# A change to a kernel

A Trainium2 kernel in raw Bass. Each change is traced through the code before it is run; then its result is given, and at the end why.

## The inputs

From the reference program:

~~~python
kernel_name = 'mk_sandwich_d2_jaxref_r8_311a29'
~~~

The reference program's inputs, by name, type and shape:

~~~text
L0_attn_x: float32 [1, 1024, 512]
L0_attn_Wq: float32 [512, 512]
L0_attn_Wkv: float32 [512, 256]
L0_attn_Wo: float32 [512, 512]
L0_attn_bo: float32 [512]
L0_ffn_gate_t: int32 [1792, 512]
L0_ffn_up_t: int32 [1792, 512]
L0_ffn_down_t: int32 [512, 1792]
L0_ffn_gate_s: float32 [1792]
L0_ffn_up_s: float32 [1792]
L0_ffn_down_s: float32 [512]
L1_ffn_gate_w: float32 [1376, 512]
L1_ffn_up_w: float32 [1376, 512]
L1_ffn_down_w: float32 [512, 1376]
L1_ffn_gate_a: float32 [16, 512]
L1_ffn_gate_b: float32 [1376, 16]
L1_ffn_up_a: float32 [16, 512]
L1_ffn_up_b: float32 [1376, 16]
L1_ffn_down_a: float32 [16, 1376]
L1_ffn_down_b: float32 [512, 16]
~~~

## The kernel

This version passes the check below. Parts that the changes do not touch are left out, as marked.

~~~python
from contextlib import ExitStack
import concourse.bass as bass
from concourse import mybir
P = 128
T, D = 1024, 512
# ... lines 6 to 14 stand in the diff
NEG = -1.0e30
LN_EPS = 1.0e-5
FF0, FF1, RANK = 1792, 1376, 16
N0, N1 = FF0 // P, -(-FF1 // P)
TAIL = FF1 - (N1 - 1) * P
FF1P = N1 * P
# ... lines 21 to 24 left out
CH, SUB = T // 2, 4
F32, F16, BF16, I32 = mybir.dt.float32, mybir.dt.float16, mybir.dt.bfloat16, mybir.dt.int32
ALU = mybir.AluOpType
ACT = mybir.ActivationFunctionType
def row_tile(pos):
# ... lines 30 to 42 stand in the diff
    def later(self, instruction):
        self.n = self.n + 1
        instruction.then_inc(self.sem, 1)
# ... lines 46 to 50 left out
def build(nc, x_in, Wq, Wkv, Wo, bo, gate_t, up_t, down_t, gate_s, up_s, down_s,
          gate_w, up_w, down_w, gate_a, gate_b, up_a, up_b, down_a, down_b, dft, power, inverse, out):
    with ExitStack() as ctx:
        def sb(name, shape, dt=F32):
            return ctx.enter_context(nc.sbuf_tensor(name, shape, dt))
        def sem(name):
            return ctx.enter_context(nc.semaphore(name))
        def dram(name, shape, dt=F32):
            return nc.dram_tensor(name, shape, dt, kind="Internal").ap()
        ARENA = 202.5
        arena = sb("arena", [P, int(ARENA * 256)])
        def room(kib, shape, dt=F32):
            n = 1
            for k in shape:
                n *= k
            words = -(-n * (4 if dt in (F32, I32) else 2) // 4)
            start = int(kib * 256)
            assert start + words <= ARENA * 256
            v = arena[:, start:start + words]
            v = v if dt == F32 else v.bitcast(dt)
            names = "abcd"[:len(shape)]
            if len(shape) > 1:
                v = v.rearrange("p (" + " ".join(names) + ") -> p " + " ".join(names),
# ... lines 74 to 87 stand in the diff
        recb = room(180, [T])
        ctxn = room(184, [T])
        vall = room(188, [NT, G, HD])
        junk = room(192, [REP, D], BF16)
        vcur = room(196, [NT, 32])
        strip = room(197, [D], BF16)
        wq = room(80, [ND, D])
        wkv = room(88, [ND, 2 * G * HD])
        wk = room(92, [ND, P])
        xnt = room(96, [ND, T])
        xn = room(152, [NT, D])
        prep_p = room(96, [2, 2, D])
        prep_n = room(104, [2, 4, D], F16)
# ... lines 101 to 112 left out
        xt = room(123, [2, 2, ND, CH], F16)
# ... lines 114 to 117 left out
        sqp = room(160, [2, ND, CH], F16)
        wt = room(168, [2, ND, CH], F16)
        nat = room(180.25, [SUB, 2, D], F16)
        hid = room(188.25, [2, 2, CH], F16)
        hs = room(192.25, [2, CH])
        sg = room(196.25, [2, CH])
        expc = room(176, [2, D])
        picked = room(200.25, [D + 2])
# ... lines 126 to 133 stand in the diff
        stats = sb("stats", [P, NT, 6])
        mv = sb("mv", [P, NT, 2])
# ... lines 136 to 144 stand in the diff
        def s_bank(g, u):
            if isinstance(g, int) and EARLY_UNITS <= UNITS * g + u < AHEAD_UNITS:
                return ps[:, (UNITS * g + u) % 4, :]
            return ps[:, u % 2, :]
        st_bank = lambda n: ps[:, 2 + 2 * (n % 2):4 + 2 * (n % 2), :]
        o_bank = ps[:, 6:8, :]
        o_flat = o_bank.rearrange("p b n -> p (b n)")
        x_loaded = [sem("x_loaded0"), sem("x_loaded1")]
        wkv_loaded, wq_loaded, wo_loaded = sem("wkv_loaded"), sem("wq_loaded"), sem("wo_loaded")
        ident_ready, ident_zero = sem("ident_ready"), sem("ident_zero")
        strip_ready = sem("strip_ready")
        dve_passed, pool_passed, sp_passed = sem("dve_passed"), sem("pool_passed"), sem("sp_passed")
        dve_chain, late_chain, pool_chain = sem("dve_chain"), sem("late_chain"), sem("pool_chain")
# ... lines 158 to 164 stand in the diff
        m3_ready, mt_ready, mt_stored, m_loaded = sem("m3_ready"), sem("mt_ready"), sem("mt_stored"), sem("m_loaded")
        st_ready, p_ready, masked, pv_done, vcur_ready = sem("st_ready"), sem("p_ready"), sem("masked"), sem("pv_done"), sem("vcur_ready")
# ... lines 167 to 170 left out
        def rsqrt(link, n):
            v, r = var[:, 0:n], rstd[:, 0:n]
            link(nc.vector.tensor_scalar(r.bitcast(I32), v.bitcast(I32), -0.5, float(0x5F3759DF), ALU.mult, ALU.add))
            for _ in range(3):
# ... lines 175 to 189 left out
        lora_clear, lora_split, lora_stacked = sem("lora_clear"), sem("lora_split"), sem("lora_stacked")
        lora_w_loaded = [sem(f"lora_w_loaded{i}") for i in range(4)]
        lora_in, lora_ready, lora_taken = sem("lora_in"), sem("lora_ready"), sem("lora_taken")
# ... lines 193 to 233 left out
        NB = 2 * N1 + ND
        A_AT = (0, D, 2 * D)
        NA = 2 * D + FF1
# ... lines 237 to 239 left out
        lora_at = room(51.5, [NA], BF16)
        lora_bs = room(56.5, [NB, P], BF16)
        lora_bt = room(63, [NB, P], BF16)
# ... lines 243 to 254 left out
        def height(m, n):
            return TAIL if m < 2 and n == N1 - 1 else P
# ... lines 257 to 260 left out
        def sp_lora(sp):
            full = (N1 - 1) * P
            for m, b in enumerate((gate_b, up_b)):
                sp.dma_start(lora_b[:, m * N1:(m + 1) * N1 - 1, :], b[0:full, :].rearrange("(n p) r -> p n r", p=P)).then_inc(lora_in, 16)
                sp.dma_start(lora_b[0:TAIL, (m + 1) * N1 - 1, :], b[full:FF1, :]).then_inc(lora_in, 16)
            sp.dma_start(lora_b[:, 2 * N1:NB, :], down_b.rearrange("(n p) r -> p n r", p=P)).then_inc(lora_in, 16)
            for at, a in zip(A_AT, (gate_a, up_a, down_a)):
                sp.dma_start(lora_a[0:RANK, at:at + a.shape[1]], a).then_inc(lora_in, 16)
# ... lines 269 to 275 stand in the diff
                return w[m][n * P:n * P + height(m, n), :]
            return w[2][n * P:(n + 1) * P, j * (FF1 // 4):(j + 1) * (FF1 // 4)]
# ... lines 278 to 297 left out
        def sp_rest(sp):
# ... lines 299 to 334 left out
            sp.wait_ge(prep_stored[0], 16 * (N1 // 2 + 1))
            sp.wait_ge(prep_stored[1], 16 * (N1 // 2))
            for piece in range(2):
                sp.dma_start_transpose(w1g[:, piece], w1n_d[piece]).then_inc(w1_loaded[0], 16)
            sp.wait_ge(prodp_ready, 4)
            for piece in range(2):
                sp.dma_start_transpose(w1u[:, piece], w1n_d[2 + piece]).then_inc(w1_loaded[1], 16)
            transposes(sp, 4, xt[:, 1])
            sp.wait_ge(gu_ready, 2 * N0)
            for piece in range(2):
                sp.dma_start_transpose(w1d[:, piece], w1dn_d[piece]).then_inc(w1_loaded[2], 16)
# ... lines 346 to 389 left out
        def pieces(dve, link, use, v):
# ... lines 391 to 395 left out
            for i in range(SUB):
                nc.vector.tensor_tensor(nat[:, i, 1, :], v[:, i, :], nat[:, i, 0, :], ALU.subtract).then_inc(nat_ready, 1)
            dve.wait_ge(nat_ready, SUB * (use + 1))
        def exponent(link, to, of, least):
            link(nc.vector.tensor_scalar(to.bitcast(I32), of.bitcast(I32), EXPONENT, None, ALU.bitwise_and))
            link(nc.vector.tensor_scalar(to, to, least, None, ALU.max))
        def inverse_of(link, to, of, shift):
            link(nc.vector.tensor_scalar(to.bitcast(I32), of.bitcast(I32), -1.0, float((254 + shift) << 23), ALU.mult, ALU.add))
# ... lines 404 to 410 stand in the diff
            link(nc.vector.tensor_copy(ap[0], a))
            link.later(nc.vector.tensor_tensor(r, b, p[:, :, slots[0][0], :], ALU.subtract))
            link(nc.vector.tensor_tensor(ar, a, ap[0], ALU.subtract))
            link.later(nc.vector.tensor_copy(p[:, :, slots[1][0], :], r))
            link(nc.vector.tensor_copy(ap[1], ar))
            link.later(nc.vector.tensor_tensor(p[:, :, slots[2][0], :], r, p[:, :, slots[1][0], :], ALU.subtract))
            for piece in range(2):
                for t in slots[piece][1:]:
# ... lines 419 to 424 stand in the diff
            exponent(link, ex0[:, 1, :], sc0[:, 1, :], 2.0 ** -40)
            inverse_of(link, ex0[:, 2, :], ex0[:, 0, :], 0)
            inverse_of(link, ex0[:, 3, :], ex0[:, 1, :], 0)
# ... lines 428 to 436 left out
        def prepare_hidden(dve, link):
            link(nc.vector.memset(e1[:, :, :], 1.0))
            def tile(ht, b, h, use):
# ... lines 440 to 450 left out
                for m in range(2):
                    nc.vector.scalar_tensor_tensor(out=prep_n[0:h, b, 2 * m + 1, :], in0=p[:, m, :], scalar=ie1[0:h, m, :],
                                                   in1=prep_n[0:h, b, 2 * m, :], op0=ALU.mult, op1=ALU.subtract).then_inc(prep_done, 1)
# ... lines 454 to 459 left out
            dve.wait_ge(prep_done, 2 * N1)
# ... lines 461 to 480 left out
        def scaled_pieces(dve, link, v, e, ie, high, low, done, stored):
# ... lines 482 to 487 left out
            nc.vector.scalar_tensor_tensor(out=low, in0=v, scalar=ie, in1=high, op0=ALU.mult, op1=ALU.subtract).then_inc(done, 1)
# ... lines 489 to 513 left out
        def spectra(dve, link, c):
            dve.wait_ge(wf_taken, 4 * (c + 1))
            dve.wait_ge(sqp_ready, 4 * (c + 1))
            half = ND // 2
            for j in range(half):
# ... lines 519 to 531 left out
                else:
                    nc.vector.tensor_tensor(prod[c][2 * j], t[:, 0, :], t[:, 1, :], ALU.add).then_inc(prod_ready, 1)
                    nc.vector.tensor_tensor(prod[c][2 * j + 1], t[:, 2, :], t[:, 3, :], ALU.subtract).then_inc(prod_ready, 1)
# ... lines 535 to 575 left out
        def lora_bank(k):
            return 6 + k % 2 if k < LORA_LATE[0] else 4 + (k - LORA_LATE[0]) % 4
        def lora_load(act, k):
            src = lora_tile((gate_w, up_w, down_w), *lora_jobs[k])
            act.dma_start(lora_w[0:src.shape[0], k % 4, 0:src.shape[1]], src).then_inc(lora_w_loaded[k % 4], 16)
# ... lines 581 to 586 left out
        def lora_take(act, k):
            m, n, _ = lora_jobs[k]
            h, w = (height(m, n), D) if m < 2 else (P, FF1 // 4)
            act.wait_ge(lora_ready, k + 1)
            if k >= 4:
                act.wait_ge(lora_stored[k % 4], 16 * (k // 4))
            nc.scalar.copy(lora_out[0:h, k % 4, 0:w], ps[0:h, lora_bank(k), 0:w]).then_inc(lora_taken, 1)
# ... lines 594 to 600 left out
        def spectrum(act, c, ft):
            k = 4 * c + ft
            act.wait_ge(f_ready, k + 1)
            nc.scalar.activation(spec[c][:, ft, :], ps[:, bank("rows", c, ft), :], ACT.Copy, scale=1.0 / (XS * TS)).then_inc(f_taken, 1)
            if k >= 2:
                act.wait_ge(sqp_ready, k - 1)
            nc.scalar.activation(sq[c][:, k % 2, :], ps[:, bank("rows", c, ft), :], ACT.Square, scale=1.0 / (4 * XS * TS)).then_inc(sq_ready, 1)
# ... lines 608 to 610 left out
            nc.scalar.copy(sqp[:, 0, ft, :], sq[c][:, k % 2, :]).then_inc(sqh_ready, 1)
        def lag_terms(act, c, i):
# ... lines 613 to 619 left out
            nc.scalar.activation(expc[:, i % 2, :], corr[c][:, i, 0:D], ACT.Exp, bias=ntop[:, 0:1]).then_inc(e_ready, 1)
        act_chain = sem("act_chain")
        def act_rest(act):
# ... lines 623 to 627 left out
            def first_spectrum():
                act.wait_ge(prep_stored[0], 16 * (N1 // 2 + 1))
                act.wait_ge(prep_stored[1], 16 * (N1 // 2))
# ... lines 631 to 640 left out
        def weight_spectrum(act, c):
            for ft in range(ND):
# ... lines 643 to 645 left out
                nc.scalar.activation(wspec[:, ft, :], ps[:, bank("spectrum", c, ft), :], ACT.Copy, scale=16.0 / TS).then_inc(wf_taken, 1)
        def product_high(act, c):
            act.wait_ge(c_ready, SUB * (c + 1))
            for k in range(4):
                act.wait_ge(prod_ready, 4 * c + k + 1)
                ft = (k // 2) + 2 * (k % 2)
                nc.scalar.copy(sqp[:, 0, ft, :], prod[c][k]).then_inc(prodh_ready, 1)
# ... lines 653 to 666 left out
        def act_ffn(act, base, tiles, gate_scale, up_scale, tail, before, q, inserts={}):
            def tile(ht, h, first):
# ... lines 669 to 674 left out
                nc.scalar.activation(sg[0:h, b, :], ps[0:h, 2 * b, :], ACT.Silu, scale=gsc[0:h, :]).then_inc(sg_ready, 1)
                nc.scalar.activation(u_sb[0:h, b, :], ps[0:h, 2 * b + 1, :], ACT.Copy, scale=usc[0:h, :]).then_inc(gu_free, 1)
            def high(ht, h, first):
                n = base + ht
                act.wait_ge(hs_ready, n + 1)
                if not first:
                    act.wait_ge(down_done, n - 1 - before)
                elif before:
                    act.wait_ge(y_ready, SUB * q)
                nc.scalar.copy(hid[0:h, 0, n % 2, :], hs[0:h, n % 2, :]).then_inc(hi_ready, 1)
# ... lines 685 to 712 left out
        def power_low(pool, c):
            for ft in range(ND):
                pool.wait_ge(sqh_ready, 4 * c + ft + 1)
                nc.gpsimd.tensor_tensor(sqp[:, 1, ft, :], sq[c][:, ft % 2, :], sqp[:, 0, ft, :], ALU.subtract).then_inc(sqp_ready, 1)
        def product_low(pool, c):
            for k in range(4):
                pool.wait_ge(prodh_ready, 4 * c + k + 1)
                ft = (k // 2) + 2 * (k % 2)
                nc.gpsimd.tensor_tensor(sqp[:, 1, ft, :], prod[c][k], sqp[:, 0, ft, :], ALU.subtract).then_inc(prodp_ready, 1)
        def pool_ffn(pool, base, tiles, tail, inserts={}):
# ... lines 723 to 730 left out
            def low(ht, h, first):
                n = base + ht
                pool.wait_ge(hi_ready, n + 1)
                nc.gpsimd.tensor_tensor(hid[0:h, 1, n % 2, :], hs[0:h, n % 2, :], hid[0:h, 0, n % 2, :], ALU.subtract).then_inc(hid_ready, 1)
# ... lines 735 to 748 left out
        def lora_job(pe, k, m, n, j):
            if k < LORA_LATE[0]:
                if k >= 2:
                    pe.wait_ge(lora_taken, k - 1)
# ... lines 753 to 760 stand in the diff
            pe.wait_ge(p_ready, 32 * G)
            def out_rows(c, i, chunks_of_ctx):
                for kt in chunks_of_ctx:
                    last = nc.tensor.matmul(ps[:, 4 + i, :], ctxt[:, kt, (SUB * c + i) * P:(SUB * c + i + 1) * P], wo[:, kt, :],
                                            start=kt == 0, stop=kt == ND - 1)
                return last
            for i in range(SUB):
                if i == 2:
                    pe.wait_ge(o_taken, G)
                out_rows(0, i, range(ND - 1))
            pe.wait_ge(ctx_stored_last, 16 * REP)
# ... lines 772 to 806 left out
            def stages(base, c, at):
                run = {}
                for ht, stage, taken, n in at:
# ... lines 810 to 812 left out
                    def before(stage=stage, free=free, taken=taken, n=n):
# ... lines 814 to 839 left out
        def product(pe, to, lhs, rhs, ready):
            for kt in range(ND):
                for w, r in THREE:
                    last = nc.tensor.matmul(to, lhs(w, kt), rhs(r, kt), start=(kt, w, r) == (0, 0, 0),
                                            stop=(kt, w, r) == (ND - 1, 1, 0))
            last.then_inc(ready, 1)
        def pe_ffn(pe, base, tiles, tail, c, k, gate, up, down, terms, down_terms, inserts={}):
            def hidden(ht, h, first):
# ... lines 848 to 851 left out
                for o, w in ((0, gate), (1, up)):
                    for kt in range(ND):
                        for t in terms:
                            last = nc.tensor.matmul(ps[0:h, 2 * (n % 2) + o, :], w(t[0])[:, kt, bass.ds(ht * P, h)],
                                                    xt[:, c, t[1], kt, :], start=(kt, t) == (0, terms[0]),
                                                    stop=(kt, t) == (ND - 1, terms[-1]))
                last.then_inc(gu_ready, 1)
            def out_of(ht, h, first, last_tile):
                n = base + ht
                pe.wait_ge(hid_ready, n + 1)
                for i in range(SUB):
                    if first:
                        pe.wait_ge(y_free, SUB * (k - 1) + i + 1)
                    for t in down_terms:
                        last = nc.tensor.matmul(ps[:, 4 + i, :], hid[0:h, t[0], n % 2, i * P:(i + 1) * P], down(t[1])[0:h, ht, :],
                                                start=first and t == down_terms[0], stop=last_tile and t == down_terms[-1])
                    if last_tile:
                        last.then_inc(y_ready, 1)
                if not last_tile:
                    last.then_inc(down_done, 1)
# ... lines 872 to 884 left out
        def for_groups(eng, body):
            body(eng, 0, 0)
            with eng.Fori(1, G - 2) as g:
                body(eng, g, 1)
            body(eng, G - 2, G - 2)
            body(eng, G - 1, G - 1)
# ... lines 891 to 899 stand in the diff
                sp.sem_inc(sp_passed)
                sp.dma_start_transpose(mt[:, :], m3[:, :]).then_inc(mt_ready, 16)
            elif hop == 1:
                sp.wait_ge(mt_ready, 16 * (g + 1))
# ... lines 904 to 912 stand in the diff
                sp.dma_start(den_d[g], osb[HD:P:32, :]).then_inc(den_stored, 16)
            elif hop == 1:
# ... lines 915 to 919 left out
            else:
                sp.wait_ge(rec_stored, 16 * (g + 1))
                for h in range(REP):
                    sp.dma_start(recb[32 * h:32 * h + 32, :], rec_d[g, h:h + 1, :].broadcast_to([32, T])).then_inc(rec_loaded, 16)
        def ctx_store(sp, g, upper, stored=None):
            sp.wait_ge(ctx_ready, g + 1)
            for h in range(REP):
                at = REP * HD * upper + HD * h
                sp.dma_start(ctxt[at:at + HD, g - ND * upper, :], ctxn[32 * h:32 * h + HD, :]).then_inc(stored or ctx_stored, 16)
        def sp_group(sp, g, shape, upper=0, w0=None):
            if shape < G - 2:
# ... lines 931 to 937 stand in the diff
                    den_hop(sp, g - 1, hop)
                if path == "max" and shape < G - 1:
# ... lines 940 to 946 left out
        def normalise(pool, g):
            pool.wait_ge(rec_loaded, 16 * REP * (g + 1))
            if not isinstance(g, int) or g > 0:
                pool.wait_ge(ctx_stored, 16 * REP * g)
            nc.gpsimd.tensor_tensor(ctxn[:, :], osb[:, :], recb[:, :], ALU.mult).then_inc(ctx_ready, 1)
        def pool_group(pool, g, shape):
            for kt in range(NT):
                pool.wait_ge(p_ready, 32 * g + 4 * kt + 4)
                diag = probs[:, kt % 2, :, kt * P:(kt + 1) * P]
                pool.sem_inc(pool_passed)
                nc.gpsimd.affine_select(out=diag, in_=diag, compare_op=ALU.is_ge, fill=0.0, base=0,
                                        pattern=[[0, REP], [1, P]], channel_multiplier=-1).then_inc(masked, 1)
                if kt == 0:
                    if shape > 0:
                        pool.wait_ge(pv_done, NT * g)
                    nc.gpsimd.tensor_copy(vcur[:, :, 0:HD], vall[:, :, g, :]).then_inc(vcur_ready, 1)
                if kt == NORM_STEP and shape > 0:
# ... lines 964 to 970 stand in the diff
                    w = k1 - k0
                    if diagonal:
                        to = mx[:, h, qt:qt + 1] if c == 0 else mx2[:, h, qt - NT // 2:qt - NT // 2 + 1]
                        if pos > 0:
                            dve.wait_ge(s_taken, UNITS * g + unit(pos - 1, h, len(chunks(row_tile(pos - 1))) - 1) + 1)
                        elif not first:
                            dve.wait_ge(s_taken, UNITS * (g - 1) + unit(NT - 1, h, len(chunks(row_tile(NT - 1))) - 1) + 1)
                        dve.sem_inc(dve_passed)
                        nc.vector.tensor_tensor_reduce(
                            out=junk[:, h, 0:w], in0=s_bank(g, u)[:, 0:w], in1=strip[:, D - w:D], scale=1.0, scalar=3.0 * NEG,
                            op0=ALU.add, op1=ALU.max, accum_out=to).then_inc(s_taken, 1)
                    else:
                        nc.vector.reduce_max(mx[:, h, qt:qt + 1], s_bank(g, u)[:, 0:w],
                                             mybir.AxisListType.X).then_inc(s_taken, 1)
        def max_pieces(dve, g):
            dve.wait_ge(s_taken, UNITS * (g + 1))
            n = Chain(dve, max_chain, 4 * g)
            half = NT // 2
            n(nc.vector.tensor_tensor(mx[:, :, half:NT], mx[:, :, half:NT], mx2[:, :, :], ALU.max))
# ... lines 990 to 997 stand in the diff
            dve.wait_ge(m3_ready, g + 1)
        max_chain = sem("max_chain")
        def ahead(g, kt, shape):
            n = NT + kt + LEAD
            if shape + n // NT >= G:
# ... lines 1003 to 1009 left out
        def dve_group(dve, g, shape):
            for kt in range(NT):
                to = ahead(g, kt, shape)
                if to:
                    row_max(dve, *to, False)
                    if to[1] == NT - 1:
                        max_pieces(dve, to[0])
                if kt == RECIPROCAL_STEP and shape > 0:
                    reciprocals(dve, g - 1)
        def take_o(act, g):
            act.wait_ge(pv_done, NT * (g + 1))
            if not isinstance(g, int) or g > 0:
                act.wait_ge(ctx_ready, g)
# ... lines 1023 to 1060 stand in the diff
            return [(max(q, kt * P), q + 2 * P) for q in range(T - 2 * P, kt * P - 2 * P, -2 * P)]
        def weighted(pe, g, kt, i, shape):
            q0, q1 = row_ranges(kt)[i]
            b, last_range = q0 // 512, i == len(row_ranges(kt)) - 1
            if i == 0:
                pe.wait_ge(p_ready, 32 * g + 4 * kt + 4)
# ... lines 1067 to 1072 left out
            for h in range(REP):
                last = nc.tensor.matmul(o_bank[32 * h:32 * h + 32, b, q0 - b * 512:q1 - b * 512], vcur[:, kt, :],
                                        probs[:, kt % 2, h, q0:q1], start=kt == 0 and q1 % 512 == 0, stop=(kt + 1) * P == (b + 1) * 512,
                                        tile_position=(0, 32 * h))
# ... lines 1077 to 1091 stand in the diff
                            weighted(pe, g, kt - 1, i, shape)
                        elif shape > 0:
                            weighted(pe, g - 1, NT - 1, i, 1)
        SUM_SLOTS = ((2,), (3, 4, 6, 7), (3, 4, 6, 7), (3, 5, 7), (1, 2, 3), (2, 3), (2, 3), (2,))
        @block.sync
        def _(sp):
            for half in range(2):
                sp.dma_start(x[:, 4 * half:4 * half + 4, :], x_in[0].rearrange("(t p) d -> p t d", p=P)[:, 4 * half:4 * half + 4, :]).then_inc(x_loaded[half], 16)
            sp.dma_start(wkv, Wkv.rearrange("(c p) n -> p c n", p=P)).then_inc(wkv_loaded, 16)
            sp.dma_start(wq, Wq.rearrange("(c p) n -> p c n", p=P)).then_inc(wq_loaded, 16)
            for upper in range(2):
                half = slice(upper * D // 2, (upper + 1) * D // 2)
                sp.dma_start(wo[upper * P // 2:(upper + 1) * P // 2, :, :],
                             Wo[half, :].rearrange("(c p) n -> p c n", p=P // 2)).then_inc(wo_loaded, 16)
            sp.wait_ge(lora_clear, 1)
            sp_lora(sp)
# ... lines 1108 to 1127 stand in the diff
                maxima_hop(sp, 0, hop)
            sp_group(sp, 0, 0, 0, 0)
# ... lines 1130 to 1132 left out
            sp_group(sp, G - 2, G - 2, 1, 2)
            sp_group(sp, G - 1, G - 1, 1)
            for hop in range(4):
                den_hop(sp, G - 1, hop)
            ctx_store(sp, G - 1, 1, ctx_stored_last)
            sp_rest(sp)
        @block.gpsimd
        def _(pool):
            nc.gpsimd.memset(ident[:, :], 0.0).then_inc(ident_zero, 1)
            pool.wait_ge(ident_zero, 1)
            nc.gpsimd.affine_select(out=ident[:, :], in_=ident[:, :], compare_op=ALU.not_equal, fill=1.0,
                                    base=0, pattern=[[-1, P]], channel_multiplier=1).then_inc(ident_ready, 1)
            nc.gpsimd.memset(strip[:, :], 0.0).then_inc(pool_chain, 1)
# ... lines 1146 to 1158 stand in the diff
            pool.dma_start(w16_d[2], down_t).then_inc(w0_cast[2], 16)
            for_groups(pool, pool_group)
            normalise(pool, G - 1)
            pool_rest(pool)
        @block.vector
        def _(dve):
# ... lines 1165 to 1171 stand in the diff
                if t == 4:
                    dve.wait_ge(x_loaded[1], 16)
# ... lines 1174 to 1178 left out
            link(nc.vector.tensor_scalar(var[:, :], mv[:, :, 1], LN_EPS, None, ALU.add))
            rsqrt(link, NT)
# ... lines 1181 to 1186 stand in the diff
                    dve.wait_ge(strip_ready, 1)
# ... lines 1188 to 1198 stand in the diff
            for pos in range(LEAD):
                row_max(dve, 1, pos, False)
            for_groups(dve, dve_group)
            reciprocals(dve, G - 1)
            dve_rest(dve)
        @block.scalar
        def _(act):
            act.wait_ge(wkv_loaded, 16)
            nc.scalar.copy(wk.rearrange("p c (g d) -> p c g d", g=G),
                           wkv.rearrange("p c (g two d) -> p c g two d", g=G, two=2)[:, :, :, 0, :]).then_inc(wk_ready, 1)
            for t in range(NT):
                act.wait_ge(xnt_psum, t + 1)
                nc.scalar.copy(xnt[:, :, t * P:(t + 1) * P],
                               ps[:, t, :].rearrange("p (c q) -> p c q", c=ND)).then_inc(xnt_ready, 1)
            for j in range(1 + ND):
                for k in LORA_IN.get(j, ()):
                    lora_take(act, k)
# ... lines 1216 to 1224 stand in the diff
                                   ps[:, 6:8, :].rearrange("p b n -> p (b n)")).then_inc(v_ready, 1)
                    for k in range(4):
# ... lines 1227 to 1232 left out
            for_groups(act, act_group)
            take_o(act, G - 1)
            act_rest(act)
        @block.tensor
        def _(pe):
            pe.wait_ge(ident_ready, 1)
            for t in range(NT):
                pe.wait_ge(xn_ready, t + 1)
                for c in range(ND):
                    last = nc.tensor.transpose(ps[:, t, c * P:(c + 1) * P], xn[:, t, c * P:(c + 1) * P], ident[:, :])
                last.then_inc(xnt_psum, 1)
            pe.wait_ge(xnt_ready, NT)
            pe.wait_ge(wkv_loaded, 16)
            kvw = wkv.rearrange("p c (g two d) -> p c g two d", g=G, two=2)
            def project(j, weights, between):
                for half in range(2):
                    for c in range(ND):
                        last = nc.tensor.matmul(ps[:, 2 + 2 * (j % 2) + half, :], weights(c), xnt[:, c, half * 512:(half + 1) * 512],
                                                start=c == 0, stop=c == ND - 1)
                        if (half, c) == (1, ND - 1):
# ... lines 1253 to 1264 stand in the diff
                                            kvw[:, c, :, 1, :], start=c == 0, stop=c == ND - 1)
            last.then_inc(v_psum, 1)
# ... lines 1267 to 1273 stand in the diff
                if j == ND:
                    pe.wait_ge(kt_loaded, 16 * len(TERMS))
                def between(i):
                    if j in LORA_IN and i < len(LORA_IN[j]):
                        lora_job(pe, LORA_IN[j][i], *lora_jobs[LORA_IN[j][i]])
# ... lines 1279 to 1285 stand in the diff
                while done * left < len(LORA_LATE) * (i + 1):
                    k = LORA_LATE[done]
                    lora_job(pe, k, *lora_jobs[k])
# ... lines 1289 to 1296 stand in the diff
    import numpy as np
    n, half = np.arange(D), D // 2
# ... lines 1299 to 1303 left out
    f = np.arange(half)
    forward = np.concatenate([np.cos(angle(n, f)), np.sin(angle(n, f))], 1)
    forward[:, half] = np.cos(angle(n, [half]))[:, 0]
# ... lines 1307 to 1325 left out
        args.append(nc.dram_tensor(name, a.shape, _mybir.dt.from_np(a.dtype), kind="ExternalInput").ap())
# ... lines 1327 to 1330 left out
    for i, (shape, dtype) in enumerate(_OUTS):
# ... lines 1332 to 1335 left out
~~~

## The check

Each version is built for the chip and then run in the instruction-level simulator with its race detector on. The run must end, and the outputs must be finite and agree with the reference within bounds. A version can fail by a data race, a semaphore race, a deadlock, NaN or inf, wrong values, a read of memory that it has not written, or a refusal by the build. The simulator fills memory that was never written with NaN and refuses most reads of bytes that still belong to an earlier tile.

## Change 1, to the kernel above

~~~diff
--- before.py
+++ after.py
@@ -6,9 +6,14 @@
 NT, ND = T // P, D // P
 H, G, HD = 32, 8, 16
 REP = H // G
-TERMS = ((0, 0), (0, 1), (1, 0), (1, 1), (0, 2), (2, 0))
+TERMS = ((0, 0), (0, 1), (1, 0))
 QROWS = HD * len(TERMS)
 MROWS = 3
+HALF = P // 2
+LORA_TERMS = ((0, 0), (0, 1), (1, 0), (1, 1), (0, 2), (2, 0))
+LROWS = HD * len(LORA_TERMS)
+S_ORDER, T_ORDER = (2, 0, 3, 1), (0, 2, 1, 3)
+MAX_SHIFT = 2.0 ** 14
 RING = 3
 LEAD = 6
 UNITS = REP * (NT // 2) * 3
@@ -30,13 +35,13 @@
     return NT - 1 - (pos - LEAD) % NT
 def unit(pos, h, c):
     before = sum(REP * len(chunks(row_tile(i))) for i in range(pos))
-    return before + len(chunks(row_tile(pos))) * h + c
+    return before + len(chunks(row_tile(pos))) * S_ORDER.index(h) + c
 def chunks(qt):
     if qt < NT // 2:
         return [(0, (qt + 1) * P, True)]
     return [(0, D, False), (D, (qt + 1) * P, True)]
 EARLY_UNITS = REP * len(chunks(row_tile(0)))
-AHEAD_UNITS = UNITS + unit(LEAD, 0, 0)
+AHEAD_UNITS = UNITS + unit(LEAD, S_ORDER[0], 0)
 class Chain:
     def __init__(self, engine, sem, base=0):
         self.engine, self.sem, self.n = engine, sem, base
@@ -74,14 +79,13 @@
                                 **{names[i]: shape[i] for i in range(len(shape))})
             return v
         x = room(0, [NT, D])
-        pc = [room(16 + 4 * i, [2, T], BF16) for i in range(3)]
-        res = room(28, [2, T])
+        pc = [room(16 + 4 * i, [2, T], F16) for i in range(2)]
         w0g = room(37, [ND, FF0], F16)
         w0u = room(51, [ND, FF0], F16)
         w0d = room(65, [N0, D], BF16)
         probs = room(80, [2, REP, T])
-        qt6 = room(112, [RING, REP, T], BF16)
-        kt6 = room(136, [G, T], BF16)
+        qt6 = room(112, [RING, REP // 2, T], F16)
+        kt6 = room(136, [G, T], F16)
         ctxt = room(152, [ND, T])
         wo = room(168, [ND, D])
         osb = room(176, [T])
@@ -126,8 +130,14 @@
         mx = sb("mx", [P, REP, NT])
         mx2 = sb("mx2", [P, REP, NT // 2])
         mr = sb("mr", [P, REP, NT])
-        m3 = sb("m3", [P, P], BF16)
-        mt = sb("mt", [P, P], BF16)
+        m3 = sb("m3", [P, P], F16)
+        mt = sb("mt", [P, P], F16)
+        wtop = sb("wtop", [P, 2])
+        wdiag = sb("wdiag", [P, 2])
+        wones = room(132, [P])
+        wscale = sb("wscale", [P, 2])
+        wexp = sb("wexp", [P, 2])
+        escale = sb("escale", [P, 1])
         dens = sb("dens", [P, 32])
         recs = sb("recs", [P, 32])
         ident = sb("ident", [P, P])
@@ -136,9 +146,9 @@
         var = sb("var", [P, NT])
         rstd = sb("rstd", [P, NT])
         nw = sb("nw", [P, 3, NT])
-        qp_d = dram("qp_d", [3, H * HD, T], BF16)
-        kp_d = dram("kp_d", [3, G * HD, T], BF16)
-        mt_d = dram("mt_d", [G, P, P], BF16)
+        qp_d = dram("qp_d", [2, H * HD, T], F16)
+        kp_d = dram("kp_d", [2, G * HD, T], F16)
+        mt_d = dram("mt_d", [G, P, P], F16)
         den_d = dram("den_d", [G, REP, T])
         rec_d = dram("rec_d", [G, REP, T])
         ps = ctx.enter_context(nc.psum_tensor("ps", [P, 8, 512], F32))
@@ -158,7 +168,9 @@
         xn_ready, xnt_psum, xnt_ready = sem("xn_ready"), sem("xnt_psum"), sem("xnt_ready")
         wk_ready = sem("wk_ready")
         proj_psum, v_psum, v_ready = sem("proj_psum"), sem("v_psum"), sem("v_ready")
-        piece0, res_ready, pieces_ready = sem("piece0"), sem("res_ready"), sem("pieces_ready")
+        piece0, pieces_ready = sem("piece0"), sem("pieces_ready")
+        wtop_ready, wtop_turned, wdiag_ready, wtop_spread, scale_ready = (
+            sem("wtop_ready"), sem("wtop_turned"), sem("wdiag_ready"), sem("wtop_spread"), sem("scale_ready"))
         pieces_stored = [sem("pieces_stored0"), sem("pieces_stored1")]
         kt_loaded, qt_loaded, ones_ready = sem("kt_loaded"), sem("qt_loaded"), sem("ones_ready")
         s_ready, s_taken = sem("s_ready"), sem("s_taken")
@@ -269,7 +281,7 @@
         def sp_lora_stack(sp):
             sp.wait_ge(lora_split, 1)
             sp.dma_start_transpose(lora_bt[:, :, :], lora_bs.rearrange("p n c -> p (n c)")).then_inc(lora_stacked, 16)
-            for t, (_, piece) in enumerate(TERMS):
+            for t, (_, piece) in enumerate(LORA_TERMS):
                 sp.dma_start(lora_at[RANK * t:RANK * (t + 1), :], lora_ap[0:RANK, piece, :]).then_inc(lora_stacked, 16)
         def lora_tile(w, m, n, j):
             if m < 2:
@@ -404,7 +416,7 @@
         def lora_pieces(dve, link):
             dve.wait_ge(lora_in, 16 * 8)
             b, r, p = lora_b[:, :, :], lora_bres[:, :, :], lora_bs.rearrange("p n (s r) -> p n s r", r=RANK)
-            slots = [[t for t in range(len(TERMS)) if TERMS[t][0] == piece] for piece in range(3)]
+            slots = [[t for t in range(len(LORA_TERMS)) if LORA_TERMS[t][0] == piece] for piece in range(3)]
             a, ar = lora_a[0:RANK, :], lora_ares[0:RANK, :]
             ap = [lora_ap[0:RANK, i, :] for i in range(3)]
             link.later(nc.vector.tensor_copy(p[:, :, slots[0][0], :], b))
@@ -419,6 +431,26 @@
                     link.later(nc.vector.tensor_copy(p[:, :, t, :], p[:, :, slots[piece][0], :]))
             link.settle()
             nc.vector.tensor_tensor(ap[2], ar, ap[1], ALU.subtract).then_inc(lora_split, 1)
+        def projection_scale(j):
+            return wscale[:, 0:1] if j else wscale[:, 1:2]
+        def projection_scales(dve, link):
+            dve.wait_ge(wq_loaded, 16)
+            nc.vector.tensor_reduce(wtop[:, 0:1], wq.rearrange("p c n -> p (c n)"), mybir.AxisListType.X, ALU.max,
+                                    apply_absolute_value=True).then_inc(wtop_ready, 1)
+            dve.wait_ge(wk_ready, 1)
+            nc.vector.tensor_reduce(wtop[:, 1:2], wk.rearrange("p c n -> p (c n)"), mybir.AxisListType.X, ALU.max,
+                                    apply_absolute_value=True).then_inc(wtop_ready, 1)
+            dve.wait_ge(wtop_turned, 1)
+            link(nc.vector.tensor_reduce(wexp[0:2, 0:1], ps[0:2, 0, 0:P], mybir.AxisListType.X, ALU.max))
+            dve.wait_ge(ident_ready, 1)
+            nc.vector.tensor_scalar(wdiag[0:2, :], ident[0:2, 0:2], wexp[0:2, 0:1], None, ALU.mult).then_inc(wdiag_ready, 1)
+            dve.wait_ge(wtop_spread, 1)
+            link(nc.vector.tensor_copy(wexp[:, :], ps[:, 1, 0:2]))
+            exponent(link, wexp[:, :], wexp[:, :], 2.0 ** -60)
+            inverse_of(link, wscale[:, :], wexp[:, :], 2)
+            nc.vector.tensor_scalar(escale[:, :], wexp[:, 0:1], wexp[:, 1:2], HD ** -0.5 / 16,
+                                    ALU.mult, ALU.mult).then_inc(scale_ready, 1)
+            dve.wait_ge(scale_ready, 1)
         def scales0(dve, link):
             dve.wait_ge(scales0_loaded, 32)
             exponent(link, ex0[:, 0, :], sc0[:, 0, :], 2.0 ** -40)
@@ -753,8 +785,8 @@
             elif k >= LORA_LATE[2]:
                 pe.wait_ge(lora_taken, max(LORA_LATE[0], k - 3))
             h, w = (height(m, n), D) if m < 2 else (P, FF1 // 4)
-            nc.tensor.matmul(ps[0:h, lora_bank(k), 0:w], lora_bt[0:QROWS, m * N1 + n, 0:h],
-                             lora_at[0:QROWS, A_AT[m] + j * w:A_AT[m] + (j + 1) * w], start=True, stop=True).then_inc(lora_ready, 1)
+            nc.tensor.matmul(ps[0:h, lora_bank(k), 0:w], lora_bt[0:LROWS, m * N1 + n, 0:h],
+                             lora_at[0:LROWS, A_AT[m] + j * w:A_AT[m] + (j + 1) * w], start=True, stop=True).then_inc(lora_ready, 1)
         def pe_rest(pe):
             pe.wait_ge(wo_loaded, 32)
             pe.wait_ge(ctx_stored, 16 * REP * (G - 1))
@@ -891,9 +923,11 @@
         HOPS = (("den", 0), ("den", 1), ("max", 0), ("den", 2), ("max", 1), ("den", 3), ("max", 2))
         RECIPROCAL_STEP, NORM_STEP, OUT_STEP = 2, 4, (0, 1)
         def load_q(sp, g):
-            for s, (qp, _) in enumerate(TERMS):
-                src = qp_d[qp].rearrange("(g h d) t -> g d h t", g=G, h=REP)
-                sp.dma_start(qt6[HD * s:HD * (s + 1), g % RING, :, :], src[g]).then_inc(qt_loaded, 16)
+            for r in range(2):
+                for s, (qp, _) in enumerate(TERMS):
+                    src = qp_d[qp].rearrange("(g r s d) t -> g r d s t", g=G, r=2, s=2)
+                    at = HALF * r + HD * s
+                    sp.dma_start(qt6[at:at + HD, g % RING, :, :], src[g, r]).then_inc(qt_loaded, 16)
         def maxima_hop(sp, g, hop):
             if hop == 0:
                 sp.wait_ge(m3_ready, g + 1)
@@ -904,9 +938,10 @@
                 sp.dma_start(mt_d[g], mt[:, :]).then_inc(mt_stored, 16)
             else:
                 sp.wait_ge(mt_stored, 16 * (g + 1))
-                sp.dma_start(qt6[QROWS:QROWS + MROWS, g % RING, :, :],
-                             mt_d[g, 0:MROWS * REP * NT, :].rearrange("(i r) q -> i (r q)", i=MROWS)
-                             .rearrange("i (h t) -> i h t", h=REP)).then_inc(m_loaded, 16)
+                for r in range(2):
+                    at = HALF * r + QROWS
+                    src = mt_d[g, 0:MROWS * REP * NT, :].rearrange("(i r s t) q -> r i s (t q)", i=MROWS, r=2, s=2)
+                    sp.dma_start(qt6[at:at + MROWS, g % RING, :, :], src[r]).then_inc(m_loaded, 16)
         def den_hop(sp, g, hop):
             if hop == 0:
                 sp.wait_ge(o_taken, g + 1)
@@ -931,7 +966,7 @@
                 if shape > 0:
                     sp.wait_ge(st_ready, 32 * g)
                 else:
-                    sp.wait_ge(qt_loaded, 2 * 16 * len(TERMS))
+                    sp.wait_ge(qt_loaded, 2 * 32 * len(TERMS))
                 load_q(sp, g + 2)
             for path, hop in HOPS:
                 if path == "den" and shape > 0:
@@ -964,7 +999,7 @@
                     normalise(pool, g - 1)
         def row_max(dve, g, pos, first):
             qt = row_tile(pos)
-            for h in range(REP):
+            for h in S_ORDER:
                 for c, (k0, k1, diagonal) in enumerate(chunks(qt)):
                     u = unit(pos, h, c)
                     dve.wait_ge(s_ready, UNITS * g + u + 1)
@@ -990,8 +1025,8 @@
             p3 = m3[:, 0:MROWS * REP * NT].rearrange("p (i h t) -> p i h t", i=MROWS, h=REP)
             if not isinstance(g, int) or g > 0:
                 dve.wait_ge(mt_ready, 16 * g)
-            n(nc.vector.tensor_scalar(p3[:, 0], mx[:, :, :], -1.0, None, ALU.mult))
-            n(nc.vector.scalar_tensor_tensor(out=mr[:, :, :], in0=mx[:, :, :], scalar=-1.0, in1=p3[:, 0],
+            n(nc.vector.tensor_scalar(p3[:, 0], mx[:, :, :], -1.0 / MAX_SHIFT, None, ALU.mult))
+            n(nc.vector.scalar_tensor_tensor(out=mr[:, :, :], in0=mx[:, :, :], scalar=-1.0 / MAX_SHIFT, in1=p3[:, 0],
                                              op0=ALU.mult, op1=ALU.subtract))
             n(nc.vector.tensor_copy(p3[:, 1], mr[:, :, :]))
             nc.vector.tensor_tensor(p3[:, 2], mr[:, :, :], p3[:, 1], ALU.subtract).then_inc(m3_ready, 1)
@@ -1023,38 +1058,40 @@
             nc.scalar.copy(osb[:, :], o_flat).then_inc(o_taken, 1)
         def act_group(act, g, shape):
             for kt in range(NT):
-                for h in range(REP):
-                    n = 32 * g + 4 * kt + h
+                for k, h in enumerate(T_ORDER):
+                    n = 32 * g + 4 * kt + k
                     act.wait_ge(st_ready, n + 1)
-                    if h == 0 and (kt >= 2 or shape > 0):
+                    if k == 0 and (kt >= 2 or shape > 0):
                         act.wait_ge(pv_done, NT * g + kt - 1)
                     nc.scalar.activation(probs[:, kt % 2, h, kt * P:T],
-                                         st_bank(h).rearrange("p b n -> p (b n)")[:, kt * P:T],
-                                         ACT.Exp, scale=HD ** -0.5).then_inc(p_ready, 1)
-                    if (kt, h) == OUT_STEP and shape > 0:
+                                         st_bank(k).rearrange("p b n -> p (b n)")[:, kt * P:T],
+                                         ACT.Exp, scale=escale[:, 0:1]).then_inc(p_ready, 1)
+                    if (kt, k) == OUT_STEP and shape > 0:
                         take_o(act, g - 1)
         def scores(pe, g, pos, h, c, first):
             qt = row_tile(pos)
             u = unit(pos, h, c)
             k0, k1, _ = chunks(qt)[c]
             if u == 0:
-                pe.wait_ge(qt_loaded, 16 * len(TERMS) * (g + 1))
+                pe.wait_ge(qt_loaded, 32 * len(TERMS) * (g + 1))
             n = UNITS * g + u
             if isinstance(g, int) and EARLY_UNITS <= n < AHEAD_UNITS:
                 pe.wait_ge(s_taken, max(EARLY_UNITS, n - 3))
                 if n < EARLY_UNITS + 4:
-                    pe.wait_ge(res_ready, 1 + ND)
+                    pe.wait_ge(pieces_ready, 1 + ND)
             elif not first or u >= 2:
                 pe.wait_ge(s_taken, n - 1)
-            nc.tensor.matmul(s_bank(g, u)[:, 0:k1 - k0], qt6[0:QROWS, g % RING, h, qt * P:(qt + 1) * P],
-                             kt6[0:QROWS, g, k0:k1], start=True, stop=True).then_inc(s_ready, 1)
-        def scores_t(pe, g, kt, h, b, shape):
-            n = 4 * kt + h
+            rows = slice(HALF * (h // 2), HALF * (h // 2) + QROWS)
+            nc.tensor.matmul(s_bank(g, u)[:, 0:k1 - k0], qt6[rows, g % RING, h % 2, qt * P:(qt + 1) * P],
+                             kt6[rows, g, k0:k1], start=True, stop=True).then_inc(s_ready, 1)
+        def scores_t(pe, g, kt, k, b, shape):
+            n, h = 4 * kt + k, T_ORDER[k]
+            rows = slice(HALF * (h // 2), HALF * (h // 2) + QROWS + MROWS)
             if b == kt // 4 and (shape > 0 or n >= 2):
                 pe.wait_ge(p_ready, 32 * g + n - 1)
             q0, q1 = max(kt * P, b * 512), (b + 1) * 512
-            last = nc.tensor.matmul(st_bank(h)[:, b, q0 - b * 512:512], kt6[0:QROWS + MROWS, g, kt * P:(kt + 1) * P],
-                                    qt6[0:QROWS + MROWS, g % RING, h, q0:q1], start=True, stop=True)
+            last = nc.tensor.matmul(st_bank(k)[:, b, q0 - b * 512:512], kt6[rows, g, kt * P:(kt + 1) * P],
+                                    qt6[rows, g % RING, h % 2, q0:q1], start=True, stop=True)
             if b == 1:
                 last.then_inc(st_ready, 1)
         def row_ranges(kt):
@@ -1077,15 +1114,15 @@
             if last_range:
                 last.then_inc(pv_done, 1)
         def pe_group(pe, g, shape):
-            pe.wait_ge(m_loaded, 16 * (g + 1))
+            pe.wait_ge(m_loaded, 32 * (g + 1))
             for kt in range(NT):
                 to = ahead(g, kt, shape)
                 halves = 2 if kt < NT // 2 else 1
                 for slot in range(REP * halves):
-                    h, half = divmod(slot, halves)
+                    k, half = divmod(slot, halves)
                     if to:
-                        scores(pe, *to, h, half, False)
-                    scores_t(pe, g, kt, h, half if halves == 2 else 1, shape)
+                        scores(pe, *to, S_ORDER[k], half, False)
+                    scores_t(pe, g, kt, k, half if halves == 2 else 1, shape)
                     if slot in SUM_SLOTS[kt]:
                         i = SUM_SLOTS[kt].index(slot)
                         if kt > 0:
@@ -1108,20 +1145,23 @@
             sp_lora_stack(sp)
             for j in range(1 + ND):
                 sp.wait_ge(pieces_ready, j + 1)
-                for i in range(3):
+                for i in range(2):
                     dst = kp_d[i] if j == 0 else qp_d[i, (j - 1) * P:j * P, :]
                     sp.dma_start(dst, pc[i][:, j % 2, :]).then_inc(pieces_stored[j % 2], 16)
                 if j == 0:
-                    sp.wait_ge(pieces_stored[0], 48)
-                    for s, (_, kp) in enumerate(TERMS):
-                        sp.dma_start(kt6[HD * s:HD * (s + 1), :, :],
-                                     kp_d[kp].rearrange("(g d) t -> d g t", g=G)).then_inc(kt_loaded, 16)
+                    sp.wait_ge(pieces_stored[0], 32)
+                    sp.wait_ge(ones_ready, 1)
+                    for r in range(2):
+                        for s, (_, kp) in enumerate(TERMS):
+                            at = HALF * r + HD * s
+                            sp.dma_start(kt6[at:at + HD, :, :],
+                                         kp_d[kp].rearrange("(g d) t -> d g t", g=G)).then_inc(kt_loaded, 16)
                 if j == 1:
-                    sp.wait_ge(pieces_stored[1], 48)
+                    sp.wait_ge(pieces_stored[1], 32)
                     load_q(sp, 0)
-                    sp.wait_ge(qt_loaded, 16 * len(TERMS))
-            sp.wait_ge(pieces_stored[0], 48 * 3)
-            sp.wait_ge(pieces_stored[1], 48 * 2)
+                    sp.wait_ge(qt_loaded, 32 * len(TERMS))
+            sp.wait_ge(pieces_stored[0], 32 * 3)
+            sp.wait_ge(pieces_stored[1], 32 * 2)
             sp_early(sp)
             load_q(sp, 1)
             for hop in range(3):
@@ -1146,13 +1186,12 @@
             pool.wait_ge(pool_chain, 1)
             nc.gpsimd.affine_select(out=strip[:, D - P:D], in_=strip[:, D - P:D], compare_op=ALU.is_ge, fill=NEG,
                                     base=0, pattern=[[-1, P]], channel_multiplier=1).then_inc(strip_ready, 1)
+            nc.gpsimd.memset(kt6[:, :, :], MAX_SHIFT).then_inc(ones_ready, 1)
             pool.wait_ge(x_loaded[1], 16)
             pool.dma_start(w16_d[0], gate_t).then_inc(w0_cast[0], 16)
             nc.gpsimd.memset(vcur[:, :, HD:HD + 1], 1.0).then_inc(pool_chain, 1)
             nc.gpsimd.memset(vcur[:, :, HD + 1:32], 0.0).then_inc(pool_chain, 1)
             pool.wait_ge(pool_chain, 3)
-            nc.gpsimd.memset(kt6[QROWS:P, :, :], 1.0).then_inc(ones_ready, 1)
-            pool.wait_ge(ones_ready, 1)
             pool.wait_ge(v_ready, 1)
             pool_lora(pool)
             pool.dma_start(w16_d[1], up_t).then_inc(w0_cast[1], 16)
@@ -1165,7 +1204,8 @@
             link = Chain(dve, dve_chain)
             link.later(nc.vector.memset(m3[:, :], 0.0))
             link(nc.vector.memset(lora_b[:, :, :], 0.0))
-            nc.vector.memset(lora_bs[:, :, QROWS:P], 0.0).then_inc(lora_clear, 1)
+            nc.vector.memset(lora_bs[:, :, LROWS:P], 0.0).then_inc(lora_clear, 1)
+            link(nc.vector.memset(wones[:, :], 1.0))
             dve.wait_ge(lora_clear, 1)
             dve.wait_ge(x_loaded[0], 16)
             for t in range(NT):
@@ -1181,6 +1221,7 @@
             for t in range(NT):
                 nc.vector.tensor_scalar(xn[:, t, :], x[:, t, :], mv[:, t, 0:1], rstd[:, t:t + 1],
                                         ALU.subtract, ALU.mult).then_inc(xn_ready, 1)
+            projection_scales(dve, link)
             lora_pieces(dve, link)
             for j in range(1 + ND):
                 if j == ND:
@@ -1188,11 +1229,9 @@
                     row_max(dve, 0, 0, True)
                 b = j % 2
                 dve.wait_ge(piece0, j + 1)
-                nc.vector.tensor_tensor(res[:, b, :], ps[:, 2 + 2 * b:4 + 2 * b, :].rearrange("p b n -> p (b n)"), pc[0][:, b, :],
-                                        ALU.subtract).then_inc(res_ready, 1)
-                dve.wait_ge(res_ready, j + 1)
-                link(nc.vector.tensor_copy(pc[1][:, b, :], res[:, b, :]))
-                nc.vector.tensor_tensor(pc[2][:, b, :], res[:, b, :], pc[1][:, b, :], ALU.subtract).then_inc(pieces_ready, 1)
+                nc.vector.scalar_tensor_tensor(out=pc[1][:, b, :], in0=ps[:, 2 + 2 * b:4 + 2 * b, :].rearrange("p b n -> p (b n)"),
+                                               scalar=projection_scale(j), in1=pc[0][:, b, :],
+                                               op0=ALU.mult, op1=ALU.subtract).then_inc(pieces_ready, 1)
             for pos in range(1, NT):
                 row_max(dve, 0, pos, True)
             max_pieces(dve, 0)
@@ -1216,9 +1255,12 @@
                 b = j % 2
                 act.wait_ge(proj_psum, j + 1)
                 if j >= 2:
-                    act.wait_ge(pieces_stored[b], 48 * (j // 2))
+                    act.wait_ge(pieces_stored[b], 32 * (j // 2))
                     act.wait_ge(pieces_ready, j - 1)
-                nc.scalar.copy(pc[0][:, b, :], ps[:, 2 + 2 * b:4 + 2 * b, :].rearrange("p b n -> p (b n)")).then_inc(piece0, 1)
+                if j == 0:
+                    act.wait_ge(scale_ready, 1)
+                nc.scalar.activation(pc[0][:, b, :], ps[:, 2 + 2 * b:4 + 2 * b, :].rearrange("p b n -> p (b n)"), ACT.Copy,
+                                     scale=projection_scale(j)).then_inc(piece0, 1)
                 if j == 0:
                     act.wait_ge(v_psum, 1)
                     nc.scalar.copy(vall[:, :, :, :].rearrange("p t g d -> p (t g d)"),
@@ -1253,12 +1295,19 @@
                             last.then_inc(proj_psum, 1)
                         between(half * ND + c)
             early = [(g, pos, h, c) for g, last_pos in ((0, NT), (1, LEAD)) for pos in range(last_pos)
-                     for h in range(REP) for c in range(len(chunks(row_tile(pos))))]
+                     for h in S_ORDER for c in range(len(chunks(row_tile(pos))))]
             def early_scores():
                 g, *rest = early.pop(0)
                 scores(pe, g, *rest, g == 0)
+            def weight_bounds(i):
+                if i == 0:
+                    pe.wait_ge(wtop_ready, 2)
+                    nc.tensor.matmul(ps[0:2, 0, 0:P], wtop[:, :], ident[:, :], start=True, stop=True).then_inc(wtop_turned, 1)
+                if i == 5:
+                    pe.wait_ge(wdiag_ready, 1)
+                    nc.tensor.matmul(ps[:, 1, 0:2], wones[0:2, :], wdiag[0:2, :], start=True, stop=True).then_inc(wtop_spread, 1)
             pe.wait_ge(wk_ready, 1)
-            project(0, lambda c: wk[:, c, :], lambda i: None)
+            project(0, lambda c: wk[:, c, :], weight_bounds)
             for t in range(NT):
                 for c in range(ND):
                     last = nc.tensor.matmul(ps[:, 6 + t // 4, (t % 4) * P:(t % 4 + 1) * P], xnt[:, c, t * P:(t + 1) * P],
@@ -1267,7 +1316,7 @@
             pe.wait_ge(wq_loaded, 16)
             for j in range(1, 1 + ND):
                 if j >= 2:
-                    pe.wait_ge(res_ready, j - 1)
+                    pe.wait_ge(pieces_ready, j - 1)
                 if j == 2:
                     pe.wait_ge(v_ready, 1)
                     pe.wait_ge(lora_stacked, 16 * 7)
@@ -1279,7 +1328,7 @@
                     if j == ND:
                         early_scores()
                 project(j, lambda c: wq[:, c, (j - 1) * P:j * P], between)
-            pe.wait_ge(res_ready, ND)
+            pe.wait_ge(pieces_ready, ND)
             done, left = 0, len(early)
             for i in range(left):
                 early_scores()
@@ -1289,8 +1338,8 @@
                     done += 1
             pe.wait_ge(lora_taken, len(lora_jobs))
             pe.wait_ge(s_taken, AHEAD_UNITS)
-            pe.wait_ge(ones_ready, 1)
-            for_groups(pe, pe_group)
+            for g in range(G):
+                pe_group(pe, g, g)
             weighted(pe, G - 1, NT - 1, 0, 1)
             pe_rest(pe)
 def tables():
~~~

### Trace

1. Hunks in order. Constants: TERMS 6 to 3, QROWS 96 to 48, HALF 64, LORA_TERMS keeps six, LROWS 96, head orders, MAX_SHIFT. `unit` indexes by `S_ORDER`. Arena: `pc` two F16 buffers, `res` gone, `qt6` `[3, 2, T]` F16, `kt6` F16. Small tensors `wtop, wdiag, wscale, wexp, escale`, and `wones` at 132. DRAM pieces become F16. Semaphores: `res_ready` out; `wtop_ready, wtop_turned, wdiag_ready, wtop_spread, scale_ready` in. LoRA uses LORA_TERMS and LROWS. New `projection_scales`. `load_q` makes six DMAs, `maxima_hop` two. Maxima are divided by MAX_SHIFT. ACT uses `T_ORDER` and `escale`. `scores` and `scores_t` take 48 or 51 rows at 0 or 64. `m_loaded` wait 32(g+1). SP stores two pieces and loads `kt6` six times. Pool memsets all of `kt6` early. DVE piece split is one instruction. `weight_bounds` uses banks 0 and 1. PE groups are unrolled.

2. Arena. `qt6` takes 3*2*1024*2 = 12 KiB, 112 to 124. `kt6` takes 16 KiB, 136 to 152. `wones` takes 132 to 132.5 KiB. `pc` takes 16 to 24. `xnt` is 96 to 112 and `xn` starts at 152, so the printed early buffers stay clear of all three. Several LoRA rooms are left out, so no claim rests on them.

3. Does the new bound chain deadlock? DVE waits `wq_loaded` (DMA) and increments `wtop_ready`, then waits `wk_ready` (first ACT copy) and increments it again. PE after the first matmul of `project(0)` waits 2 and writes `ps[0:2, 0, 0:P]`; `pe.wait_ge(xnt_ready, NT)` has already freed that bank. DVE reduces it, signals `wdiag_ready`, and PE at i = 5 writes bank 1, then increments `wtop_spread`. ACT needs `proj_psum` 1 and `scale_ready` 1; neither depends on ACT beyond `wk`. The cycle question closes there.

4. Values of the bound. `wtop.T @ ident` gives [2, 128]. Its row maxima times `ident[0:2, 0:2]` give a diagonal, and ones of K = 2 spread it to [128, 2]. `inverse_of` with shift 2 gives exponent field 256 - e, that is 4 / 2^(e-127). The product of the two scales is 16 over both powers, and `escale` holds both powers times `HD ** -0.5 / 16`. j = 0 picks column 1, the `wk` column. Consistent. `wones` is written through `link` ahead of `wdiag_ready`, on which PE waits.

5. F16 range. MAX_SHIFT is 16384, below the format's maximum. Maxima are divided by it and multiplied back by the `kt6` rows 48:51 and 112:115, which keep the memset value because the loads cover 0:48 and 64:112. Three pieces keep the shift accurate.

6. Row tiles. Heads 0, 1 use rows from 0, heads 2, 3 from 64. The PSUM page of the Trainium skill warns that TensorE writes from different row tiles into one bank and quadrant collide. Units n and n+1 alternate banks, and unit n waits `s_taken` n - 1, so unit n - 2 was read. In the early window four banks rotate with a wait of n - 3. `st_bank(k)` alternates, with `p_ready` 32g + n - 1 before reuse. No two row tiles share a live bank.

7. `row_tile(0)` = 7 - (-6 mod 8) = 5, two chunks, so EARLY_UNITS is 8, equal to the eight `between` calls of the last projection. PE's early list and DVE's `row_max` both walk `S_ORDER`, as `unit` numbers it. ACT's count 32g + 4kt + k matches PE's k.

8. Queries. `load_q` increments 6*16 = 96 = 32*3 per group. SP waits 96 before `load_q(sp, 1)` and 192 before group 2's load, so a wait for group g can be met only by that group's increments. Later loads follow `st_ready`, which PE gives after its own wait. The source `(g r s d)` puts h = 2r + s, matching `h // 2` and `h % 2`. `m_loaded` gets 32 per group and PE waits 32(g+1); group g+1's maxima need PE scores issued after that wait. These counts agree.

9. Stored pieces. Each j adds 32. Waits: 32 for j = 0 and j = 1, `32 * (j // 2)` on ACT, and at the end 96 for j = 0, 2, 4 and 64 for j = 1, 3. Correct.

10. Keys. Pool: `memset(kt6[:, :, :], MAX_SHIFT).then_inc(ones_ready, 1)`, and SP waits `ones_ready` 1 before loading. Then `for r in range(2)` and three terms each do `.then_inc(kt_loaded, 16)`: six DMAs, total 96. The reader, in a line the diff leaves alone, is `pe.wait_ge(kt_loaded, 16 * len(TERMS))` at j == ND. `len(TERMS)` is now 3, so it waits for 48. Before, six DMAs gave 96 against a wait of 96. Query and maxima waits doubled; this one did not.

11. Can something else order all six? SP issues them back to back with no wait between, and never waits on `kt_loaded`. The following `pieces_stored[1]` and `qt_loaded` waits are on other semaphores. The DMA page of the Trainium skill says completion is not FIFO per issuing engine, and that only the full count means that all of a DMA's data has landed. So 48 may come from any three of six, or from partial engine counts of all six. No other printed PE wait touches `kt_loaded`.

12. Consequence. The first early unit has h = `S_ORDER[0]` = 2, rows 64:112, exactly the r = 1 loads issued last. The wait for 48 does not by itself order its operand `kt6[rows, g, k0:k1]` after their writes. The removed `ones_ready` wait on PE would have been covered through SP only if the key loads were waited for in full.

13. Remaining places. Unrolled PE groups pass shape = g, giving integer g; `s_bank` switches only below AHEAD_UNITS, which PE's group loop has passed. `pool_chain` still reaches 3. `lora_bt` rows 0:96 fit LROWS.

14. Weighing. The key loads arrive long before the last projection, so values would likely come out right, but the wait of 48 against six unordered increments of 16 is ambiguous on every schedule. The wait is met before the matmul it should protect, so the ambiguous semaphore is expected to be reported first. The forecast is a failure by semaphore race.

Verdict before the run: it fails with a semaphore race (chance of passing: 10 in 100).

### Result

The version failed with a semaphore race.

~~~text
SemaphoreRace: PE (I-5044) waits for semaphore $130 kt_loaded >= 48, which can be met by SP (I-80) (incremented it to 16), SP (I-81) (incremented it to 32), SP (I-82) (incremented it to 48) and also by SP (I-83) (incremented it to 64), SP (I-84) (incremented it to 80), SP (I-85) (incremented it to 96): on hardware the wait may pass after either.
~~~

## Trying a fix

Steps 10 and 11 found it. Semaphore $130 is `kt_loaded`; PE's I-5044 is the j == ND wait for 48. SP's I-80 to I-82 are the r = 0 key loads, to 48; I-83 to I-85 the r = 1 loads, to 96. The wait must require all six.

~~~diff
--- before.py
+++ after.py
@@ -1322,5 +1322,5 @@
                     pe.wait_ge(lora_stacked, 16 * 7)
                 if j == ND:
-                    pe.wait_ge(kt_loaded, 16 * len(TERMS))
+                    pe.wait_ge(kt_loaded, 32 * len(TERMS))
                 def between(i):
                     if j in LORA_IN and i < len(LORA_IN[j]):
~~~

The wait becomes 96, the sum of six increments of 16, so no further increment exists to confuse it, and both row halves are ordered before the first score. No cycle arises, since the key loads need only the j = 0 pieces and `ones_ready`. The query, maxima and stored-piece counts already agree. A second fault could remain in left-out arena rooms or in the F16 precision, so a pass is likely but not certain. Chance of passing: 86 in 100.

The patched version passed the check.

The pass confirms that a wait for 96 suffices in the simulator; the patched version was not run on a chip. The patch cures the fault and gives up no part of the change; no other printed wait reads `kt_loaded`. The forecast's "need only the j = 0 pieces and `ones_ready`" is false: in SP's program order the key loads also follow waits such as `sp.wait_ge(lora_split, 1)`. The run met no deadlock.

## Why change 1 failed

The deciding rule is in the DMA page of the Trainium skill: completion is not FIFO per issuing engine, and an intermediate count does not tell which bytes have landed. Before the change the wait was for the full total, which no smaller set of loads could reach. The r = 1 increments are ordered neither after the wait nor after the increments that it was to count. So a count of 48 by itself does not keep PE from reading `kt6` before a load lands. Whether a chip would do so was not tested.

The trace in hindsight. The forecast was right, and by the real cause. Step 10 decided it; step 12 named the reader.

One statement in step 10 is false: "Query and maxima waits doubled". PE's maxima wait doubled, from 16(g+1) to 32(g+1). Its query wait stayed at 96(g+1), since 16 × 6 = 32 × 3; its factor changed, not its value. Step 3 also says of `proj_psum` and `scale_ready` that "neither depends on ACT beyond `wk`". That is false: PE waits `pe.wait_ge(xnt_ready, NT)` before `project(0)`, and ACT gives those increments. ACT makes the `xnt` copies earlier in its own program than the wait for `proj_psum`, so no cycle follows. The last sentence of step 12 is false as well: SP issues every key load after `sp.wait_ge(ones_ready, 1)`, so even the wait for 48 places PE after Pool's memset. What that wait leaves unordered is the writes of the key loads.

The patched version does not have the ambiguous wait that step 14 names. That version's pass also shows, for the simulator, no deadlock in the bound chain of step 3 and no race in the query counts of step 8. The pass does not settle the row tiles of step 6 for the chip. It settles nothing about the chip.

To carry over. When a change alters the length of a list or the number of DMAs issued per entry, recount every wait on the semaphores that those DMAs increment, including waits in lines the diff does not touch. The count must cover every load whose data the reader needs and that no other wait orders before the reader, and an increment that it leaves out must be ordered after the wait or after the increments that it counts.
